# A change to a kernel

A Trainium2 kernel in Tile. Each change is traced through the code before it is run; then its result is given, and at the end why.

## The inputs

From the reference program:

~~~python
kernel_name = 'mk_perceiver_d2_seqx_r2_9e5c8c'
~~~

The reference program's inputs, by name, type and shape:

~~~text
x: float32 [8, 64, 512]
ctx_1024: float32 [8, 1601, 512]
mask_BxS2_bf1: bool [8, 1601]
L0_xattn_Wq: float32 [1024, 512]
L0_xattn_Wkv: float32 [2048, 512]
L0_xattn_Wout: float32 [512, 1024]
L0_xattn_b_out: float32 [512]
L0_attn_q_w: float32 [1024, 512]
L0_attn_k_w: float32 [256, 512]
L0_attn_v_w: float32 [256, 512]
L0_attn_o_w: float32 [512, 1024]
L0_attn_dw_r: float32 [512, 1, 7]
L0_attn_pw_r: float32 [512, 512]
L0_attn_dw_i: float32 [512, 1, 7]
L0_attn_pw_i: float32 [512, 512]
L0_attn_gate_w: float32 [512, 512]
L0_attn_alpha_raw: float32 [1]
L0_ffn_W_proj: float32 [512, 512]
L0_ffn_b_proj: float32 [512]
L0_ffn_W_gate: float32 [512, 8]
L0_ffn_W1: float32 [8, 512, 2048]
L0_ffn_b1: float32 [8, 2048]
L0_ffn_ln1_g: float32 [8, 2048]
L0_ffn_ln1_b: float32 [8, 2048]
L0_ffn_W2: float32 [8, 2048, 512]
L0_ffn_b2: float32 [8, 512]
L0_ffn_ln_g: float32 [512]
L0_ffn_ln_b: float32 [512]
L1_xattn_Wq: float32 [512, 512]
L1_xattn_bq: float32 [512]
L1_xattn_Wk: float32 [512, 512]
L1_xattn_bk: float32 [512]
L1_xattn_Wv: float32 [512, 512]
L1_xattn_bv: float32 [512]
L1_xattn_Wp: float32 [512, 512]
L1_xattn_bp: float32 [512]
L1_xattn_q_gamma: float32 [32]
L1_xattn_q_beta: float32 [32]
L1_xattn_k_gamma: float32 [32]
L1_xattn_k_beta: float32 [32]
L1_attn_Wq: float32 [512, 512]
L1_attn_Wk: float32 [512, 512]
L1_attn_Wv: float32 [512, 512]
L1_attn_u: float32 [16, 32]
L1_attn_v: float32 [16, 32]
L1_attn_Wo: float32 [512, 512]
L1_attn_bo: float32 [512]
L1_ffn_w1: float32 [2048, 512]
L1_ffn_b1: float32 [2048]
L1_ffn_w2: float32 [512, 2048]
L1_ffn_b2: float32 [512]
~~~

## The kernel

This version passes the check below. Parts that the changes do not touch are left out, as marked.

~~~python
import functools
from contextlib import ExitStack
import numpy as np
import concourse.bass as bass
import concourse.tile as tile
from concourse import mybir
from concourse.bass import ds, ts
from concourse.masks import make_identity
F32 = mybir.dt.float32
BF16 = mybir.dt.bfloat16
U8 = mybir.dt.uint8
U32 = mybir.dt.uint32
# ... lines 13 to 15 left out
PSUM = bass.MemoryType.PSUM
DRAM = bass.MemoryType.DRAM
P = 128
B, S, D = 8, 64, 512
NT = B * S // P
DC = D // P
# ... lines 22 to 28 left out
class Ctx:
    def __init__(self, tc, pool):
# ... lines 31 to 33 left out
        self.ident = pool.tile([P, P], F32, tag="ident", name="ident")
# ... lines 35 to 37 left out
    def copy(self, out, in_):
        self.turn += 1
        if self.turn % 2:
            self.nc.vector.tensor_copy(out, in_)
        else:
            self.nc.scalar.copy(out, in_)
# ... lines 44 to 60 left out
    def normalizer(self, pool, x, known=None):
        _, mv, rstd = known or self.statistics(pool, x)
# ... lines 63 to 89 left out
NK = len(KT)
# ... lines 91 to 93 left out
NPAIR = LAST // 2
# ... lines 95 to 102 left out
def l0_xattn(K, x, d, ternary):
    tc, nc = K.tc, K.nc
    with ExitStack() as es:
        wp = es.enter_context(tc.tile_pool(name="a_w", bufs=1))
        cp = es.enter_context(tc.tile_pool(name="a_ctx", bufs=NPAIR))
# ... lines 108 to 121 left out
        zp = es.enter_context(tc.tile_pool(name="a_z", bufs=1))
# ... lines 123 to 171 left out
        def piece(shape, name):
            return zp.tile([P, 1024], F32, tag="piece", name=name, bufs=2).rearrange(
                "p (a b) -> p a b", b=shape[-1]
            )
        REST = (NT - 1) * P
        def columns_of(norm, n):
            xnT = zp.tile([P, DC, REST], F32, tag="xnT", name="xnT")
            for t in range(n):
                xn = zp.tile([P, D], F32, tag="xn", name="xn")
                norm(t, xn)
                ps = ps_m.tile([P, DC, P], F32, tag="mm", name="xt_ps")
                for c in range(DC):
                    nc.tensor.transpose(ps[:, c, :], xn[:, ts(c, P)], K.ident)
                K.copy(xnT[:, :, ts(t, P)], ps)
            return xnT
        def keys_side(pair, c, wk, qT):
            for h in range(2):
                nc.tensor.matmul(
                    pair[h], lhsT=wk[ds(h * H2, H2), ts(c, P)], rhs=qT[ds(h * H2, H2), :], start=True, stop=True
                )
        def keys_side_of_rest(xnT):
            for g in range(NG):
# ... lines 194 to 197 left out
                ps = ps_m.tile([P, HALF], F32, tag="mm", name="q_ps")[:, :REST]
# ... lines 199 to 203 left out
                for c in range(DC):
                    pair = [ps_m.tile([P, HALF], F32, tag="mm", name="qk_ps")[:, :REST] for _ in range(2)]
                    keys_side(pair, c, w[:, 1, :], qT)
                    stage = zp.tile([P, B - 2, 2, S], F32, tag="stage", name="stage", bufs=2)
                    for h in range(2):
                        K.copy(stage[:, :, h, :], pair[h].rearrange("p (b q) -> p b q", q=S))
# ... lines 210 to 215 left out
        def some(n):
            for _ in range(n):
# ... lines 218 to 233 left out
        m8 = wp.tile([B * NK, P], U8, tag="m8", name="m8")
        m32 = wp.tile([B * NK, P], F32, tag="m32", name="m32")
# ... lines 236 to 238 left out
        place = [tp.tile([P, 4, 3, QH], F32, tag="pt", name="stage").rearrange("p a b q -> p (a b q)") for _ in range(2)]
        qk = wp.tile([P, DC, HALF], F32, tag="qk", name="qk")
        qT = piece([NG, P], "qT")
        def keys_side_of_first(j):
            n = j + 1
            for i in range(NG // 2):
                g = j * (NG // 2) + i
                pair = [(ps_m.tile([P, DC, 2, S], F32, tag="mm", name="qk_ps") if j else bank([P, DC, 2, S], "qk_ps")) for _ in range(2)]
                for c in range(DC):
                    keys_side([ps[:, c].rearrange("p b q -> p (b q)") for ps in pair], c, wk[:, g, :], qT[:, g, :])
                k, at = divmod((0, 4)[j] + n * i, 6)
                stage = place[k][:, ds(at * DC * P, n * DC * P)].rearrange("p (b c h q) -> p b c h q", b=n, c=DC, h=2)
                for h in range(2):
                    if j:
                        K.copy(stage[:, :, :, h, :], pair[h].rearrange("p c b q -> p b c q"))
                    else:
                        K.copy(qk[:, :, ds(g * P + h * S, S)], pair[h][:, :, 0, :])
                        K.copy(stage[:, 0, :, h, :], pair[h][:, :, 1, :])
# ... lines 257 to 261 left out
        for j in range(2):
# ... lines 263 to 273 left out
            if j == 0:
                for _ in keys_side_of_first(0):
# ... lines 276 to 279 left out
        ps = ps_m.tile([P, B * NK], F32, tag="mm", name="m_ps")
        nc.tensor.transpose(ps, m32, K.ident[: B * NK, : B * NK])
        nc.vector.tensor_scalar(
            bias.rearrange("p b k -> p (b k)"), ps, 1.0, -MASKED, ALU.subtract, ALU.mult
# ... lines 284 to 289 left out
                ternary.scales(ps_m.tile([P, 16], F32, tag="mm", name="w_ps"), ones[:, 0:1])
# ... lines 291 to 293 left out
        class Run:
            def __init__(self):
                self.before = None
            def add(self, mul, take):
# ... lines 298 to 322 left out
            def fourth(self):
                if self.before:
                    mul, take, x_, _ = self.before
# ... lines 326 to 331 left out
        class Scores:
# ... lines 333 to 335 left out
            def keep(self, out, ps):
                nc.scalar.copy(out, ps)
            p1 = u2 = p5 = keep
            def sum(self, j, n, ps, other):
                nc.vector.scalar_tensor_tensor(
                    self.s[:, self.k + j, ts(n, QH)], ps, self.bias[j], other, ALU.add, ALU.add
# ... lines 342 to 352 left out
        def scores(b, qkt, ctxT):
# ... lines 354 to 356 left out
            right = {
# ... lines 358 to 360 left out
            ps = ps_m.tile([P, HALF], F32, tag="mm", name="s_ps")
# ... lines 362 to 365 left out
            for i in range(NPAIR):
                def mul(ps, n, start, i=i):
                    for e in range(2):
                        nc.tensor.matmul(
                            ps,
                            lhsT=ctxT[i][:, Quarters.LEFT[n], ts(e, P)],
                            rhs=right[n][:, e, :],
# ... lines 373 to 376 left out
                run.add(mul, Scores(s, m, b, i))
# ... lines 378 to 380 left out
        def top_of(m):
            ps = ps_m.tile([P, 4, P], F32, tag="mm", name="m_ps")
            for i in range(4):
                nc.tensor.transpose(ps[:, i, :], m[:, ts(i, P)], K.ident)
            top = tp.tile([P, 4], F32, tag="top", name="top")
            nc.vector.tensor_reduce(top, ps, AX.X, ALU.max)
            ps = ps_m.tile([P, HALF], F32, tag="mm", name="top_ps")
            for i in range(4):
                nc.tensor.matmul(
                    ps[:, ts(i, P)], lhsT=top[:, i : i + 1].to_broadcast([P, P]), rhs=K.ident, start=True, stop=True
                )
            return ps
        def softmax(s, top):
            parts = []
            for k in (LAST, *range(0, LAST, 2)):
                n = min(2, NK - k)
                nc.vector.tensor_sub(s[:, k : k + n], s[:, k : k + n], top.unsqueeze(1).to_broadcast([P, n, HALF]))
# ... lines 398 to 413 left out
        class Mixed:
# ... lines 415 to 418 left out
            def keep(self, out, ps, h, n):
                if self.first:
                    nc.scalar.copy(out, ps)
# ... lines 422 to 427 left out
            def p5(self, out, ps):
                if self.first:
                    w = ps_m.tile([P, HALF], F32, tag="mm", name="w_ps")[:, :QH]
                    self.tail(w, 1, 1, True)
                    nc.scalar.copy(out, w)
# ... lines 433 to 445 left out
            def c21(self, ps):
                if self.first:
                    self.tail(ps, 1, 0, False)
                    nc.scalar.copy(self.of(1, 0), ps)
                else:
                    nc.vector.tensor_add(self.of(1, 0), ps, self.of(1, 0))
        def attend(half, s, soft, ctx, o):
# ... lines 453 to 457 left out
            for part, right in enumerate(parts):
                pairs = range(3 * part, 3 * part + 3)
                for m in range(2):
                    def mul(ps, n, start, m=m, pairs=pairs, right=right):
                        for i, pair in enumerate(pairs):
                            nc.tensor.matmul(
                                ps,
                                lhsT=ctx[pair][:, Quarters.LEFT[n], ts(m, P)],
                                rhs=right[n][:, i, :],
# ... lines 467 to 479 left out
                    run.add(mul, Mixed(a, m, part == 0, tail))
                    some(2 * part)
# ... lines 482 to 484 left out
            sums = ps_m.tile([P, NG // 2, S], F32, tag="mm", name="sum_ps")
            for h in range(2):
                nc.tensor.matmul(sums[ds(h * H2, H2)], lhsT=ones, rhs=total4[:, :, h, :], start=True, stop=True)
            rs = tp.tile([P, NG // 2, S], F32, tag="rs", name="rs", bufs=1)
            nc.vector.reciprocal(rs, sums)
            ps = ps_m.tile([P, NG // 2, S], F32, tag="mm", name="v_ps")
            for g in range(NG // 2):
                for c in range(DC):
                    for h in range(2):
                        nc.tensor.matmul(
                            ps[ds(h * H2, H2), g, :],
                            lhsT=wvT[:, c, ds(g * P + h * H2, H2)],
# ... lines 497 to 501 left out
        def project_out(t, o):
            ps = ps_m.tile([P, D], F32, tag="mm", name="o_ps")
            for k in range(0, NG, 3):
                n = min(3, NG - k)
                w = cp.tile([P, 7, QH], F32, tag="pair", name="wo")[:, :6, :]
# ... lines 507 to 511 left out
                nc.sync.dma_start(w, d["L0x_Wo"][ds(k * P, n * P), :].rearrange("(g p) n -> p g n", p=P))
# ... lines 513 to 515 left out
                        ps, lhsT=o[:, g].rearrange("p b q -> p (b q)"), rhs=w[:, i, :], start=g == 0, stop=g == NG - 1
                    )
            nc.vector.tensor_add(x[:, t, :], x[:, t, :], bo)
            nc.vector.tensor_add(x[:, t, :], x[:, t, :], ps)
        o = tp.tile([P, NG, 2, S], F32, tag="o", name="o", bufs=1)
        before = None
        for step in range(2 * B + 1):
            if step < 2 * B:
                b, half = divmod(step, 2)
                if step:
                    now, ctxT = queries_of(b, half), load_columns(b)
                    if half == 0:
                        nc.sync.dma_start(
                            ctxT_tail[:, :, :TAIL], d["ctxT"][b, :, LAST * P :].rearrange("(c p) n -> p c n", p=P)
                        )
                s, m = scores(b, now, ctxT)
                top = top_of(m)
                if step == 1:
                    between = keys_side_of_rest(columns_of(norm_rest, NT - 1))
            if before:
                b0, half0 = divmod(step - 1, 2)
                attend(half0, *before, load_rows(b0), o[:, :, b0 % 2, :])
                if half0 and b0 + 1 < B:
                    nc.sync.dma_start(ctx_tail[:TAIL], d["ctx"][b0 + 1, LAST * P :, :])
            if step < 2 * B:
                before = s, softmax(s, top)
            aside(step)
            if step == 3:
                some(5 * NG)
            if step and step % 4 == 0:
                project_out(step // 4 - 1, o)
                if step < 2 * B:
                    o = tp.tile([P, NG, 2, S], F32, tag="o", name="o", bufs=1)
NLOW = 4
NHIGH = 29
KS = 7
PADL = NHIGH + KS - 1
def fourier_constants():
    n = np.arange(S)
    f = np.arange(S // 2 + 1)
    ang = 2 * np.pi * ((f[:, None] * n[None, :]) % S) / S
    fwd = np.stack([np.cos(ang), -np.sin(ang)])
    w = np.where((f == 0) | (f == S // 2), 1.0, 2.0)[:, None] / S
# ... lines 559 to 577 stand in the diff
        for part in range(2):
            low[b, :, b, part] = fwd[part, :NLOW].T
            ilow[b, part, :, b] = inv[part, :NLOW]
    group = np.arange(64) // NLOW
# ... lines 582 to 591 stand in the diff
    }
    return {k: v.astype(np.float32) for k, v in f32.items()}
# ... lines 594 to 624 stand in the diff
        xl = bp.tile([64, D], F32, tag="xl", name="xl")
        ps = pm.tile([P, D], F32, tag="mm", name="xl_ps")
# ... lines 627 to 640 stand in the diff
        for g in range(NG):
            for c in range(DC):
                nc.tensor.matmul(
                    ps[:, g, :], lhsT=qw[:, c, ts(g, P)], rhs=xlT[:, c, :], start=c == 0, stop=c == DC - 1
                )
# ... lines 646 to 651 stand in the diff
            for c in range(DC):
                nc.tensor.matmul(
# ... lines 654 to 684 stand in the diff
        pT = bp.tile([P, 4, P], F32, tag="pT", name="pT")
        ps = pm.tile([P, 4, P], F32, tag="mm", name="pT_ps")
# ... lines 687 to 696 stand in the diff
                ps[:64],
                lhsT=pT[:, n // 2, ds(64 * (n % 2), 64)],
                rhs=ow[:, n // 2, n % 2, :],
                start=n == 0,
# ... lines 701 to 708 stand in the diff
                src = xc[:, c, part].rearrange("p t b l -> p (t b) l")
                for j in range(KS):
                    w = dw[:, c, part, j : j + 1]
                    if j == 0:
                        nc.vector.tensor_scalar_mul(y, src[:, :, ds(j, NHIGH)], w)
# ... lines 714 to 755 stand in the diff
    shape = list(s.shape)
    m = pool.tile([P, NG], F32, tag="sm_m", name="sm_m")
    rs = pool.tile([P, NG], F32, tag="sm_rs", name="sm_rs")
    nc.vector.tensor_reduce(m, s, AX.X, ALU.max)
    nc.vector.tensor_sub(s, s, m.unsqueeze(2).to_broadcast(shape))
    nc.scalar.activation(s, s, AF.Exp)
    nc.vector.tensor_reduce(m, s, AX.X, ALU.add)
    nc.vector.reciprocal(rs, m)
    return rs
def pairs_attend(K, pool, psum, s, rs, vs, e, shared):
    nc = K.nc
    pT = pool.tile([64, NG, P], F32, tag="pa_pT", name="pa_pT")
    for g in range(0, NG, 4):
        ps = psum.tile([P, 4, P], F32, tag="mm", name="pa_t")
        for i in range(4):
            nc.tensor.transpose(ps[:64, i, :], s[:, g + i, :], K.ident)
        K.copy(pT[:, ds(g, 4), :], ps[:64])
    o = pool.tile([P, NG, e], F32, tag="pa_o", name="pa_o")
    ps = psum.tile([P, NG, 64], F32, tag="mm", name="pa_ps")
    for g in range(NG):
        nc.tensor.matmul(ps[:, g, :], lhsT=pT[:, g, :], rhs=vs[g], start=True, stop=True)
    own_heads(K, o, ps, rs, e, shared)
    return o
def own_heads(K, o, ps, rs, e, shared=False):
    if shared:
        K.nc.vector.tensor_mul(o, ps, rs.unsqueeze(2).to_broadcast([P, NG, e]))
        return
    for h in range(2):
        r = ds(64 * h, 64)
        K.nc.vector.tensor_mul(
            o[r], ps[r, :, ds(e * h, e)], rs[r].unsqueeze(2).to_broadcast([64, NG, e])
        )
E_ = 8
HID = 2048
CAP = 128
def routing_constants():
    i = np.arange(P)
    return {
        "c_before": (i[:, None] < i[None, :]).astype(np.float32),
        "c_slot": np.broadcast_to(i.astype(np.float32), (P, P)),
        "c_zero": np.zeros((P, D), np.float32),
        "c_order": np.broadcast_to((E_ - np.arange(E_)).astype(np.float32), (P, NT, E_)),
    }
# ... lines 799 to 801 left out
        self.K, self.pool, self.d = K, pool, d
        self.more = None
# ... lines 804 to 827 left out
def l0_ffn(K, x, d, experts, slots, done, ahead):
    tc, nc = K.tc, K.nc
    with ExitStack() as es:
        wp = es.enter_context(tc.tile_pool(name="c_w", bufs=1))
        bp = es.enter_context(tc.tile_pool(name="c_b", bufs=1))
        lp = es.enter_context(tc.tile_pool(name="c_l", bufs=2))
        experts.more = es.enter_context(tc.tile_pool(name="c_m", bufs=experts.MORE))
        ph = es.enter_context(tc.tile_pool(name="c_psh", bufs=4, space=PSUM))
        pt = es.enter_context(tc.tile_pool(name="c_pst", bufs=2, space=PSUM))
        pm = es.enter_context(tc.tile_pool(name="c_psm", bufs=2, space=PSUM))
        def weight(name, shape, src):
            t = wp.tile(shape, F32, tag=name, name=name)
            nc.scalar.dma_start(t, src)
            return t
        wg = experts.wg
        bpj = weight("L0f_bp", [P, D], bcast_rows(d["L0f_bp"]))
        before = weight("c_before", [P, P], d["c_before"])
        slot = weight("c_slot", [P, P], d["c_slot"])
        order = weight("c_order", [P, NT, E_], d["c_order"])
        g1 = weight("L0f_g1", [P, E_, 16], d["L0f_g1"])
        be1 = weight("L0f_be1", [P, E_, 16], d["L0f_be1"])
        lg = weight("L0f_lg", [P, D], bcast_rows(d["L0f_lg"]))
        lb = weight("L0f_lb", [P, D], bcast_rows(d["L0f_lb"]))
        ones = wp.tile([P, P], F32, tag="ones", name="ones")
        nc.gpsimd.memset(ones, 1.0)
        xf = bp.tile([P, NT, D], F32, tag="xf", name="xf")
        key = bp.tile([P, NT], F32, tag="key", name="key")
        index = bp.tile([P, NT], U32, tag="index", name="index")
        with tc.tile_pool(name="c_q", bufs=1) as qp:
            wpj = experts.wpj
            xn = qp.tile([P, NT, D], F32, tag="xn", name="xn")
            xT = qp.tile([P, DC, B * S], F32, tag="xT", name="xT")
            K.layernorm(lp, x, xn)
            K.tokens_to_columns(pt, "t", xn, xT)
            for t in range(NT):
                ps = pm.tile([P, D], F32, tag="mm", name="xf_ps")
# ... lines 864 to 866 left out
            xfT = qp.tile([P, DC, B * S], F32, tag="xT", name="xfT")
            K.tokens_to_columns(pt, "t", xf, xfT)
            logit = qp.tile([P, NT, E_], F32, tag="logit", name="logit")
            ps = pm.tile([P, NT, E_], F32, tag="mm", name="logit_ps")
# ... lines 871 to 877 left out
            wide = top.unsqueeze(2).to_broadcast([P, NT, E_])
            one = qp.tile([P, NT, E_], F32, tag="one", name="one")
            nc.vector.tensor_reduce(top, logit, AX.X, ALU.max)
            nc.vector.tensor_tensor(one, logit, wide, ALU.is_equal)
            nc.vector.tensor_mul(one, one, order)
            nc.vector.tensor_reduce(top, one, AX.X, ALU.max)
            nc.vector.tensor_tensor(one, one, wide, ALU.is_equal)
            ps = pm.tile([P, NT * E_], F32, tag="mm", name="rank_ps")
            earlier = qp.tile([P, NT, E_], F32, tag="earlier", name="earlier")
# ... lines 887 to 894 left out
            nc.vector.tensor_reduce(place_in, rank, AX.X, ALU.add)
            nc.vector.tensor_scalar(top, top, -float(CAP), float(CAP * E_), ALU.mult, ALU.add)
            nc.vector.tensor_add(key, top, place_in)
            nc.vector.tensor_scalar(place_in, place_in, float(CAP), float(2 * CAP * E_), ALU.is_ge, ALU.mult)
# ... lines 899 to 905 left out
        rp = es.enter_context(tc.tile_pool(name="c_r", bufs=2))
        for t in range(NT):
            nc.gpsimd.tensor_add(x[:, t, :], x[:, t, :], lb)
        def gather(e):
            b1 = rp.tile([P, HID], F32, tag="b1", name="b1")
            b2 = rp.tile([P, D], F32, tag="b2", name="b2")
            nc.scalar.dma_start(b1, bcast_rows(d["L0f_b1"][e]))
            nc.scalar.dma_start(b2, bcast_rows(d["L0f_b2"][e]))
            tok = rp.tile([P, DC, CAP], F32, tag="tok", name="tok")
            ps = pm.tile([P, DC, CAP], F32, tag="mm", name="tok_ps")
            rows = rp.tile([P, NT, P], F32, tag="rows", name="rows")
            if e > 1:
                nc.scalar.dma_start(rows, slots[ts(e, CAP), :].rearrange("p (c n) -> p c n", n=P))
                for c in range(DC):
                    nc.tensor.transpose(ps[:, c, :], rows[:, c, :], K.ident)
            else:
                for t in range(NT):
                    nc.vector.tensor_scalar(
                        rows[:, t, :], slot, float(CAP * e), key[:, t : t + 1], ALU.add, ALU.is_equal
# ... lines 925 to 932 left out
        class Hidden:
            def __init__(self, e, got):
                self.e, (self.tok, self.b1, self.b2) = e, got
                self.w1, self.w2 = experts.held.pop(e)
                self.h = rp.tile([P, HID], F32, tag="h", name="h")
                self.st = rp.tile([P, 4, 6], F32, tag="st", name="st")
                self.hT = rp.tile([P, 16, CAP], F32, tag="hT", name="hT")
            def block(self, n):
                h = self.h[:, ts(n, 512)]
                ps = ph.tile([P, 512], F32, tag="h", name="h_ps")
# ... lines 943 to 948 left out
            def norm(self):
                mv = rp.tile([P, 2], F32, tag="mv", name="mv")
                var = rp.tile([P, 1], F32, tag="var", name="var")
                rstd = rp.tile([P, 1], F32, tag="rstd", name="rstd")
                nc.vector.bn_aggr(mv, self.st.rearrange("p n s -> p (n s)"))
                K.rsqrt(rstd, mv[:, 1:2], 1.0, EPS, var)
                nc.vector.tensor_scalar(self.h, self.h, mv[:, 0:1], rstd, ALU.subtract, ALU.mult)
            def turn(self, n):
                ps = pt.tile([P, 4, CAP], F32, tag="t", name="hT_ps")
                for i in range(4):
                    f = 4 * n + i
                    nc.tensor.transpose(ps[:, i, :], self.h[:, ts(f, P)], K.ident)
                    nc.scalar.activation(
                        self.hT[:, f, :], ps[:, i, :], AF.Gelu,
                        bias=be1[:, self.e, f : f + 1], scale=g1[:, self.e, f : f + 1],
                    )
            def out(self):
                ps = pm.tile([P, D], F32, tag="mm", name="oe_ps")
# ... lines 967 to 970 left out
                oe = rp.tile([P, D], F32, tag="oe", name="oe")
# ... lines 972 to 974 left out
        now, after = Hidden(0, gather(0)), gather(1)
# ... lines 976 to 997 left out
        o = bp.tile([P, NT, D], F32, tag="xf", name="o")
# ... lines 999 to 1005 left out
        for t in range(NT):
            _, mv, rstd = K.statistics(lp, o[:, t : t + 1, :], functools.partial(K.root, lp))
            nc.vector.scalar_tensor_tensor(o[:, t, :], o[:, t, :], mv[:, 0, 0:1], lg, ALU.subtract, ALU.mult)
            nc.vector.scalar_tensor_tensor(x[:, t, :], o[:, t, :], rstd[:, 0:1], x[:, t, :], ALU.mult, ALU.add)
DH = 32
def center_weights(K, pool, w, name):
    nc = K.nc
    for c in range(w.shape[1]):
        m = pool.tile([P, 16], F32, tag=name, name=name)
        w3 = w[:, c, :].rearrange("p (h e) -> p h e", e=DH)
        nc.vector.tensor_reduce(m, w3, AX.X, ALU.add)
        nc.vector.tensor_scalar_mul(m, m, 1.0 / DH)
        nc.vector.tensor_sub(w3, w3, m.unsqueeze(2).to_broadcast([P, 16, DH]))
class Ahead:
    def __init__(self, K, d, keys, queries):
        self.K, self.d, self.pool, self.queries = K, d, keys, queries
    def load(self):
        nc, d = self.K.nc, self.d
        def weight(pool, name, shape, src):
            t = pool.tile(shape, F32, tag=name, name=name)
            nc.sync.dma_start(t, src)
            return t
        def chunks(src):
            return src.rearrange("(c p) n -> p c n", p=P)
        self.wk = weight(self.pool, "L1x_WkT", [P, DC, D], chunks(d["L1x_WkT"]))
        self.bk = weight(self.pool, "L1x_bk", [P, DC], d["L1x_bk"])
        self.across = weight(self.pool, "c_center", [P, P], d["c_center"])
        self.wq = weight(self.queries, "L1x_WqT", [P, DC, D], chunks(d["L1x_WqT"]))
        self.bq = weight(self.queries, "L1x_bq", [P, D], bcast_rows(d["L1x_bq"]))
        self.ctxT = [
            weight(self.queries, f"ctxT{i}", [P, DC, n], chunks(d["ctxT"][0, :, k0 : k0 + n])) for i, (k0, n) in enumerate(CK[:2])
        ]
    def center(self):
        for w in self.wk, self.wq, self.bq.unsqueeze(1):
            center_weights(self.K, self.pool, w, "mean")
def scale_heads(K, pool, y):
# ... lines 1042 to 1047 left out
    nc.vector.tensor_reduce(v, sq.rearrange("p (h e) -> p h e", e=DH), AX.X, ALU.add)
    K.root(pool, r, v, 1.0 / DH, EPS, v)
    nc.vector.tensor_mul(y3, y3, r.unsqueeze(2).to_broadcast([P, 16, DH]))
CK = [(0, 384), (384, 384), (768, 384), (1152, NKV - 1152)]
def l1_xattn(K, x, d, ahead, queries_done, in_last):
    tc, nc = K.tc, K.nc
    NK = len(KT)
    with ExitStack() as es:
        ep = es.enter_context(tc.tile_pool(name="d_e", bufs=1))
        cp = es.enter_context(tc.tile_pool(name="d_c", bufs=5))
        qp = es.enter_context(tc.tile_pool(name="d_sq", bufs=4))
        vp = es.enter_context(tc.tile_pool(name="d_v", bufs=1))
        wp = es.enter_context(tc.tile_pool(name="d_w", bufs=1))
        rp = es.enter_context(tc.tile_pool(name="d_r", bufs=3))
        ps_s = es.enter_context(tc.tile_pool(name="d_ps_s", bufs=3, space=PSUM))
        ps_t = es.enter_context(tc.tile_pool(name="d_ps_t", bufs=2, space=PSUM))
        ps_m = es.enter_context(tc.tile_pool(name="d_ps_m", bufs=2, space=PSUM))
        ps_a = es.enter_context(tc.tile_pool(name="d_ps_a", bufs=1, space=PSUM))
        def weight(pool, name, shape, src):
            t = pool.tile(shape, F32, tag=name, name=name)
            nc.sync.dma_start(t, src)
            return t
        def chunked(pool, name):
            return weight(pool, name, [P, DC, D], d[name].rearrange("(c p) n -> p c n", p=P))
        def place():
            return cp.tile([P, DC, CK[-1][1]], F32, tag="ctxT", name="ctxT")
# ... lines 1074 to 1079 left out
        ctxT = [place() for _ in range(4)]
# ... lines 1081 to 1083 left out
        sel = weight(wp, "c_heads", [P, 64], d["c_heads"])
        past = weight(wp, "c_past", [P, 1], d["c_past"])
        wv = chunked(vp, "L1x_WvT")
        ln = weight(wp, "L1x_ln", [P, 4], d["L1x_ln"])
        bv = weight(wp, "L1x_bv", [P, DC], d["L1x_bv"])
        qb = wp.tile([P, DC, B, 2, S], F32, tag="qb", name="qb")
        wo = chunked(wp, "L1x_Wp")
        bo = weight(wp, "L1x_bp", [P, D], bcast_rows(d["L1x_bp"]))
# ... lines 1092 to 1102 left out
        ps = ps_t.tile([P, DC], F32, tag="t", name="bk_ps")
        nc.tensor.matmul(ps, lhsT=ahead.across, rhs=bk, start=True, stop=True)
        nc.vector.tensor_copy(bk, ps)
        def project_keys(ctxT, c, r):
            sums = None
            for i, (k0, n) in enumerate(CK):
                ps = ps_m.tile([P, D], F32, tag="mm", name="k_ps")
# ... lines 1110 to 1114 left out
                nc.scalar.activation(kT[c][:, ds(k0, n)], ps[:, :n], AF.Identity, bias=bk[:, c : c + 1], scale=1.0)
# ... lines 1116 to 1123 left out
        def deviations():
            for sq, g, r in pending:
                n = CK[2 * g + 1][1]
                ps = ps_t.tile([P, D], F32, tag="t", name="sum_ps")
                for j in range(2):
                    m = CK[2 * g + j][1]
                    nc.tensor.matmul(ps[ds(64 * j, 64), :m], lhsT=sel, rhs=sq[j][:, :m], start=True, stop=True)
                rows = last_sums if g else rp.tile([P, 384], F32, tag="sums", name="sums", bufs=2)
                nc.scalar.copy(rows[:, :384], ps[:, :384])
                if n > 384:
                    nc.scalar.copy(rows[64:, 384:n], ps[64:, 384:n])
                tiles = 4 if g else 3
                ps = ps_t.tile([P, 4, 68], F32, tag="t", name="sumT_ps")
                for t in range(tiles):
                    nc.tensor.transpose(ps[:, t, :], rows[:68, ts(t, P)], K.ident[:68, :68])
                for j in range(2):
                    at, n = 3 * (2 * g + j), tiles if j else 3
                    nc.vector.tensor_scalar(
                        r[:, at : at + n, :], ps[:, :n, ds(64 * j, 4)], 1.0 / DH, EPS, ALU.mult, ALU.add
                    )
                at, n = 6 * g, tiles + 3
# ... lines 1145 to 1148 left out
        def new_r():
            return rp.tile([P, NK, 4], F32, tag="r", name="r", bufs=8)
# ... lines 1151 to 1154 left out
        ps = ps_m.tile([P, D], F32, tag="mm", name="bo_ps")
# ... lines 1156 to 1160 left out
        with tc.tile_pool(name="d_q", bufs=1) as tq, tc.tile_pool(name="d_l", bufs=2) as lp:
            wq, bq = ahead.wq, ahead.bq
            xn = tq.tile([P, NT, D], F32, tag="xn", name="xn")
# ... lines 1164 to 1169 left out
                ps = ps_m.tile([P, D], F32, tag="mm", name="q_ps")
# ... lines 1171 to 1192 left out
        def project_values(ctxT, k):
            i = min(k // 3, 3)
            k0, kn = KT[k]
            at = k0 - CK[i][0]
            ps = ps_m.tile([P, D], F32, tag="mm", name="v_ps")
# ... lines 1198 to 1267 left out
            ps = ps_m.tile([P, D], F32, tag="mm", name="out_ps")
# ... lines 1269 to 1328 left out
def positions():
    pos = np.arange(S - 1, -1, -1, dtype=np.float32)
    inv = (1.0 / 10000.0 ** (np.arange(0, DH, 2, dtype=np.float32) / np.float32(DH))).astype(np.float32)
    ang = (pos[:, None] * inv[None, :]).astype(np.float64)
    r = np.concatenate([np.sin(ang), np.cos(ang)], axis=-1).astype(np.float32)
    of = np.arange(P) // DH % 2
# ... lines 1335 to 1338 left out
class TernaryWeights:
    PIECES = 16
    def __init__(self, K, pool, memory, d):
# ... lines 1342 to 1344 left out
        self.part = pool.tile([P, 2, 8], F32, tag="wpart", name="wpart")
# ... lines 1346 to 1400 left out
def l1_tail(K, x, d, w, known):
    tc, nc = K.tc, K.nc
    FIRST = NT - 1
    with ExitStack() as es:
        ep = es.enter_context(tc.tile_pool(name="e_e", bufs=1, reuse_waits="tile"))
        wp = es.enter_context(tc.tile_pool(name="e_w", bufs=1, reuse_waits="tile"))
        rp = es.enter_context(tc.tile_pool(name="e_r", bufs=2))
        dp = es.enter_context(tc.tile_pool(name="e_d", bufs=1, space=DRAM))
        pe = es.enter_context(tc.tile_pool(name="e_pse", bufs=3, space=PSUM))
        pm = es.enter_context(tc.tile_pool(name="e_psm", bufs=3, space=PSUM))
# ... lines 1411 to 1420 left out
        def weight(pool, name, shape, src):
            t = pool.tile(shape, F32, tag=name, name=name)
            nc.sync.dma_start(t, src)
            return t
        def chunked(t, name):
            t = t.rearrange("p (c n) -> p c n", n=D)
            nc.sync.dma_start(t, d[name].rearrange("(c p) n -> p c n", p=P))
            return t
# ... lines 1429 to 1436 left out
        class Group:
# ... lines 1438 to 1441 left out
            def turn(self):
                for i, t in enumerate(self.tiles):
                    xn = ep.tile([P, D], F32, tag="xn", name="xn")
# ... lines 1445 to 1534 left out
                ps = psum.tile([P, D], F32, tag=tag, name="v_ps")
# ... lines 1536 to 1541 left out
        def probabilities(t):
# ... lines 1543 to 1549 left out
            wide = m.unsqueeze(2).to_broadcast([P, 16, S])
# ... lines 1551 to 1560 left out
                ps = pm.tile([P, D], F32, tag="mm", name="pT_ps")
# ... lines 1562 to 1565 left out
        def attend(t, pT):
            o = [
                pm.tile([P, D], F32, tag="mm", name="o_ps").rearrange("p (c h q) -> p c h q", c=DC, h=2)
# ... lines 1569 to 1589 left out
            ps = pm.tile([P, D], F32, tag="mm", name="out_ps")
# ... lines 1591 to 1650 left out
            ps = pm.tile([P, D], F32, tag="mm", name="o2_ps")
# ... lines 1652 to 1682 left out
def program(tc, d):
    nc = tc.nc
    with tc.tile_pool(name="const", bufs=1) as cp, tc.tile_pool(name="memory", bufs=1, space=DRAM) as memory:
        K = Ctx(tc, cp)
# ... lines 1687 to 1691 left out
        with tc.tile_pool(name="experts", bufs=4) as ep:
# ... lines 1693 to 1701 left out
            ahead = Ahead(
                K, d,
                keys.enter_context(tc.tile_pool(name="keys", bufs=1, side="right")),
                queries.enter_context(tc.tile_pool(name="queries", bufs=1, side="right")),
# ... lines 1706 to 1708 left out
        with tc.tile_pool(name="early", bufs=NT - 1) as sp:
# ... lines 1710 to 1717 left out
def layout(i):
    wkv = i["L0_xattn_Wkv"]
    kw = i["L0_attn_k_w"].reshape(4, 1, 64, D)
    dw = np.stack([i["L0_attn_dw_r"][:, 0], i["L0_attn_dw_i"][:, 0]], 1)
# ... lines 1722 to 1796 left out
~~~

## The check

Each version is built for the chip and then run in the instruction-level simulator with its race detector on. The run must end, and the outputs must be finite and agree with the reference within bounds. A version can fail by a data race, a semaphore race, a deadlock, NaN or inf, wrong values, a read of memory that it has not written, or a refusal by the build. The simulator fills memory that was never written with NaN and refuses most reads of bytes that still belong to an earlier tile. Tile gives a tile its slot at its first write; tiles of one tag take their slots in the order in which the code first writes them, while other ready work may be reordered; a deadlock over slots is found when the kernel is built.

## Change 1, to the kernel above

~~~diff
--- before.py
+++ after.py
@@ -559,19 +559,17 @@
     inv = np.stack([w * np.cos(ang), -w * np.sin(ang)])
     inv[1, 0] = inv[1, S // 2] = 0.0
     conv = np.zeros((2, S, 2, 2, PADL))
-    high = np.zeros((2, S, 2, 64))
-    ihigh = np.zeros((2, 64, 2, S))
-    mean = np.zeros((2, S, 2))
-    spread = np.zeros((NT, 2, NT, 2, 64))
+    ihigh = np.zeros((2, 2, 64, 2, S))
+    mix = np.zeros((2, S, 2, S))
+    spread = np.zeros((NT, 2, NT, 64))
     for b in range(2):
         at = slice(b * NHIGH, (b + 1) * NHIGH)
         for part in range(2):
             conv[b, :, part, b, KS - 1 :] = fwd[part, NLOW:].T
-            high[b, :, part, at] = fwd[part, NLOW:].T
-            ihigh[part, at, b, :] = inv[part, NLOW:]
-            for t in range(NT):
-                spread[t, b, t, part, at] = 1.0
-        mean[b, :, b] = 1.0 / S
+            ihigh[:, part, at, b, :] = inv[part, NLOW:]
+            mix[b, :, b, :] += fwd[part, NLOW:].T @ inv[part, NLOW:]
+        for t in range(NT):
+            spread[t, b, t, at] = 1.0
     low = np.zeros((B, S, B, 2, NLOW))
     ilow = np.zeros((B, 2, NLOW, B, S))
     for b in range(B):
@@ -582,10 +580,9 @@
     apart = np.where(group[:, None] == group[None, :], 0.0, -FMAX)
     f32 = {
         "c_conv": conv.reshape(P, 4 * PADL),
-        "c_high": high.reshape(P, P),
-        "c_ihigh": ihigh.reshape(P, P),
-        "c_mean": mean.reshape(P, 2),
-        "c_spread": spread.reshape(B, NT * P),
+        "c_mix": mix.reshape(P, P),
+        "c_ihigh": ihigh.transpose(0, 2, 1, 3, 4).reshape(P, 2 * P),
+        "c_spread": spread.reshape(B, NT * 64),
         "c_low": low.reshape(NT, P, 64),
         "c_ilow": ilow.reshape(64, B * S),
         "c_apart": np.concatenate([apart, apart]),
@@ -594,31 +591,35 @@
 def l0_attn(K, x, d, after_loads):
     tc, nc = K.tc, K.nc
     with ExitStack() as es:
-        wp = es.enter_context(tc.tile_pool(name="b_w", bufs=1))
-        bp = es.enter_context(tc.tile_pool(name="b_b", bufs=1))
-        rp = es.enter_context(tc.tile_pool(name="b_r", bufs=2))
-        pm = es.enter_context(tc.tile_pool(name="b_ps", bufs=6, space=PSUM))
-        def weight(name, shape, src):
-            t = wp.tile(shape, F32, tag=name, name=name)
+        cp = es.enter_context(tc.tile_pool(name="b_c", bufs=1, side="right", reuse_waits="tile"))
+        wp = es.enter_context(tc.tile_pool(name="b_w", bufs=1, reuse_waits="tile"))
+        bp = es.enter_context(tc.tile_pool(name="b_b", bufs=1, reuse_waits="tile"))
+        rp = es.enter_context(tc.tile_pool(name="b_r", bufs=2, reuse_waits="tile"))
+        pm = es.enter_context(tc.tile_pool(name="b_ps", bufs=4, space=PSUM))
+        ph = es.enter_context(tc.tile_pool(name="b_psh", bufs=4, space=PSUM))
+        def weight(pool, name, shape, src):
+            t = pool.tile(shape, F32, tag=name, name=name)
             nc.sync.dma_start(t, src)
             return t
         def const(name):
             a = d[name]
-            return weight(name, list(a.shape), a)
+            return weight(cp, name, list(a.shape), a)
         def chunked(name):
             a = d[name]
-            return weight(name, [P, DC, a.shape[1]], a.rearrange("(c p) n -> p c n", p=P))
-        low = weight("c_low", [P, NT, 64], d["c_low"].rearrange("t p n -> p t n"))
-        conv, high, mean, spread = const("c_conv"), const("c_high"), const("c_mean"), const("c_spread")
-        dw = weight("L0a_dw", [P, DC, 2, KS], d["L0a_dw"])
+            return weight(wp, name, [P, DC, a.shape[1]], a.rearrange("(c p) n -> p c n", p=P))
+        low = weight(cp, "c_low", [P, NT, 64], d["c_low"].rearrange("t p n -> p t n"))
+        conv = const("c_conv")
+        dw = weight(cp, "L0a_dw", [P, DC, 2, KS], d["L0a_dw"])
         qw, kw, vw = chunked("L0a_qwT"), chunked("L0a_kwT"), chunked("L0a_vwT")
-        apart, ilow, ihigh = const("c_apart"), const("c_ilow"), const("c_ihigh")
+        apart, spread = const("c_apart"), const("c_spread")
+        gw = chunked("L0a_gwT")
+        alpha = cp.tile([64, 2], F32, tag="alpha", name="alpha")
+        raw = cp.tile([64, 1], F32, tag="alpha_raw", name="alpha_raw")
+        nc.sync.dma_start(raw, d["L0a_alpha"].unsqueeze(0).partition_broadcast(64))
+        ow = weight(wp, "L0a_ow", [P, 4, 2, D], d["L0a_ow"].rearrange("c h p n -> p c h n"))
         pw = [chunked("L0a_pwrT"), chunked("L0a_pwiT")]
-        gw = chunked("L0a_gwT")
-        ow = weight("L0a_ow", [P, 4, 2, D], d["L0a_ow"].rearrange("c h p n -> p c h n"))
-        alpha = wp.tile([64, 2], F32, tag="alpha", name="alpha")
-        raw = wp.tile([64, 1], F32, tag="alpha_raw", name="alpha_raw")
-        nc.sync.dma_start(raw, d["L0a_alpha"].unsqueeze(0).partition_broadcast(64))
+        mix, ilow = const("c_mix"), const("c_ilow")
+        ihigh = weight(cp, "c_ihigh", [P, 2, P], d["c_ihigh"].rearrange("p (r n) -> p r n", r=2))
         after_loads()
         xn = bp.tile([P, NT, D], F32, tag="xn", name="xn")
         K.layernorm(rp, x, xn)
@@ -627,14 +628,31 @@
         for t in range(NT):
             nc.tensor.matmul(ps[:64], lhsT=low[:, t, :], rhs=xn[:, t, :], start=t == 0, stop=t == NT - 1)
         nc.vector.tensor_copy(xl, ps[:64])
+        wide = [P, DC * 2 * NT * 2 * PADL]
+        xc = bp.tile(wide, F32, tag="xc", name="xc").rearrange(
+            "p (c r t b l) -> p c r t b l", c=DC, r=2, t=NT, b=2
+        )
+        def channels(c):
+            for t in range(NT):
+                ps = pm.tile([P, 2, 2, 2, PADL], F32, tag="mm", name="xc_ps")
+                for i in range(2):
+                    nc.tensor.matmul(
+                        ps[:, i].rearrange("p r b l -> p (r b l)"),
+                        lhsT=xn[:, t, ts(c + i, P)],
+                        rhs=conv,
+                        start=True,
+                        stop=True,
+                    )
+                for i in range(2):
+                    K.copy(xc[:, c + i, :, t], ps[:, i])
+        channels(0)
         xlT = bp.tile([P, DC, 64], F32, tag="xlT", name="xlT")
         ps = pm.tile([P, DC, 64], F32, tag="mm", name="xlT_ps")
         for c in range(DC):
-            for t in range(NT):
-                nc.tensor.matmul(
-                    ps[:, c, :], lhsT=xn[:, t, ts(c, P)], rhs=low[:, t, :], start=t == 0, stop=t == NT - 1
-                )
+            nc.tensor.transpose(ps[:, c, :], xl[:, ts(c, P)], K.ident[:64, :64])
         nc.vector.tensor_copy(xlT, ps)
+        mT = bp.tile([P, DC, B], F32, tag="mT", name="mT")
+        nc.vector.tensor_scalar_mul(mT, xlT.rearrange("p c (b k) -> p c b k", b=B)[:, :, :, 0], 1.0 / S)
         qb = bp.tile([P, NG, P], F32, tag="qb", name="qb")
         nc.gpsimd.memset(qb, 0.0)
         ps = pm.tile([P, NG, 64], F32, tag="mm", name="q_ps")
@@ -646,6 +664,7 @@
         for h in range(2):
             r = ds(64 * h, 64)
             nc.scalar.mul(qb[r, :, ds(64 * h, 64)], ps[r], 64**-0.5)
+        channels(2)
         kT = bp.tile([P, 4, 64], F32, tag="kT", name="kT")
         ps = pm.tile([P, 4, 64], F32, tag="mm", name="k_ps")
         for g in range(4):
@@ -654,31 +673,26 @@
                     ps[:, g, :], lhsT=kw[:, c, ts(g, P)], rhs=xlT[:, c, :], start=c == 0, stop=c == DC - 1
                 )
         nc.vector.tensor_copy(kT, ps)
-        v = bp.tile([64, 256], F32, tag="v", name="v")
-        ps = pm.tile([P, 256], F32, tag="mm", name="v_ps")
-        for c in range(DC):
-            nc.tensor.matmul(ps[:64], lhsT=xlT[:, c, :], rhs=vw[:, c, :], start=c == 0, stop=c == DC - 1)
-        nc.vector.tensor_copy(v, ps[:64])
-        xc = bp.tile([P, DC, 2, NT, 2, PADL], F32, tag="xc", name="xc")
-        for t in range(NT):
-            for c in range(0, DC, 2):
-                ps = pm.tile([P, 2, 2, 2, PADL], F32, tag="mm", name="xc_ps")
-                for i in range(2):
-                    nc.tensor.matmul(
-                        ps[:, i].rearrange("p r b l -> p (r b l)"),
-                        lhsT=xn[:, t, ts(c + i, P)],
-                        rhs=conv,
-                        start=True,
-                        stop=True,
-                    )
-                for i in range(2):
-                    K.copy(xc[:, c + i, :, t], ps[:, i])
         s = bp.tile([P, NG, 64], F32, tag="s", name="s")
         ps = pm.tile([P, NG, 64], F32, tag="mm", name="s_ps")
         for g in range(NG):
             nc.tensor.matmul(ps[:, g, :], lhsT=qb[:, g, :], rhs=kT[:, g // 2, :], start=True, stop=True)
         nc.vector.tensor_add(s, ps, apart.unsqueeze(1).to_broadcast([P, NG, 64]))
         rs = softmax_rows(K, rp, s)
+        v = bp.tile([64, 256], F32, tag="v", name="v")
+        ps = pm.tile([P, 256], F32, tag="mm", name="v_ps")
+        for c in range(DC):
+            nc.tensor.matmul(ps[:64], lhsT=xlT[:, c, :], rhs=vw[:, c, :], start=c == 0, stop=c == DC - 1)
+        nc.vector.tensor_copy(v, ps[:64])
+        gates = bp.tile([B, D], F32, tag="gates", name="gates")
+        ps = pm.tile([P, D], F32, tag="mm", name="g_ps")
+        for c in range(DC):
+            nc.tensor.matmul(ps[:B], lhsT=mT[:, c, :], rhs=gw[:, c, :], start=c == 0, stop=c == DC - 1)
+        nc.scalar.activation(gates, ps[:B], AF.Sigmoid)
+        nc.scalar.activation(alpha[:, 0:1], raw, AF.Sigmoid)
+        nc.vector.tensor_scalar(alpha[:, 1:2], alpha[:, 0:1], -1.0, 1.0, ALU.mult, ALU.add)
+        fused = bp.tile([64, D], F32, tag="fused", name="fused")
+        nc.vector.tensor_scalar_mul(fused, xl, alpha[:, 1:2])
         p = pairs_attend(
             K, bp, pm, s, rs, [v[:, ds(64 * (g // 2), 64)] for g in range(NG)], 64, shared=True
         )
@@ -687,10 +701,6 @@
         for i in range(4):
             nc.tensor.transpose(ps[:, i, :], p[:, ts(i, 2), :].rearrange("p g e -> p (g e)"), K.ident)
         nc.vector.tensor_copy(pT, ps)
-        nc.scalar.activation(alpha[:, 0:1], raw, AF.Sigmoid)
-        nc.vector.tensor_scalar(alpha[:, 1:2], alpha[:, 0:1], -1.0, 1.0, ALU.mult, ALU.add)
-        fused = bp.tile([64, D], F32, tag="fused", name="fused")
-        nc.vector.tensor_scalar_mul(fused, xl, alpha[:, 1:2])
         ps = pm.tile([P, D], F32, tag="mm", name="a_ps")
         for n in range(8):
             nc.tensor.matmul(
@@ -701,8 +711,9 @@
                 stop=n == 7,
             )
         nc.vector.scalar_tensor_tensor(fused, ps[:64], alpha[:, 0:1], fused, ALU.mult, ALU.add)
-        z = bp.tile([P, DC, NT, 2, 64], F32, tag="z", name="z")
-        nc.gpsimd.memset(z, 0.0)
+        z = bp.tile([P, DC, 2, NT, 64], F32, tag="z", name="z")
+        nc.gpsimd.memset(z.rearrange("p c r t n -> p (c r t) n")[:, :, 2 * NHIGH :], 0.0)
+        hs = [[ph.tile([P, D], F32, tag="h", name="h_ps") for _ in range(2)] for _ in range(2)]
         for c in range(DC):
             for part in range(2):
                 y = rp.tile([P, B, NHIGH], F32, tag="y", name="y")
@@ -714,42 +725,33 @@
                     else:
                         nc.vector.scalar_tensor_tensor(y, src[:, :, ds(j, NHIGH)], w, y, ALU.mult, ALU.add)
                 nc.scalar.activation(
-                    z[:, c, :, part, : 2 * NHIGH], y.rearrange("p (t b) l -> p t (b l)", b=2), AF.Gelu
+                    z[:, c, part, :, : 2 * NHIGH], y.rearrange("p (t b) l -> p t (b l)", b=2), AF.Gelu
                 )
-        mT = bp.tile([P, DC, B], F32, tag="mT", name="mT")
-        ps = pm.tile([P, DC, B], F32, tag="mm", name="mT_ps")
-        for c in range(DC):
-            for t in range(NT):
-                nc.tensor.matmul(ps[:, c, ts(t, 2)], lhsT=xn[:, t, ts(c, P)], rhs=mean, start=True, stop=True)
-        nc.vector.tensor_copy(mT, ps)
-        gates = bp.tile([B, D], F32, tag="gates", name="gates")
-        ps = pm.tile([P, D], F32, tag="mm", name="g_ps")
-        for c in range(DC):
-            nc.tensor.matmul(ps[:B], lhsT=mT[:, c, :], rhs=gw[:, c, :], start=c == 0, stop=c == DC - 1)
-        nc.scalar.activation(gates, ps[:B], AF.Sigmoid)
-        for t in range(NT):
-            gate = rp.tile([P, D], F32, tag="gate", name="gate")
-            ps = pm.tile([P, D], F32, tag="mm", name="gate_ps")
-            nc.tensor.matmul(ps, lhsT=spread[:, ts(t, P)], rhs=gates, start=True, stop=True)
-            nc.scalar.copy(gate, ps)
-            ps = pm.tile([P, D], F32, tag="mm", name="h_ps")
-            for part in range(2):
-                for c in range(DC):
+                for u in range(2):
                     nc.tensor.matmul(
-                        ps[ds(64 * part, 64)],
-                        lhsT=z[:, c, t, part, :],
+                        hs[u][part],
+                        lhsT=z[:, c, part, ts(u, 2), :].rearrange("p t n -> p (t n)"),
                         rhs=pw[part][:, c, :],
                         start=c == 0,
                         stop=c == DC - 1,
                     )
-            a = rp.tile([P, D], F32, tag="a", name="a")
-            nc.vector.tensor_mul(a, ps, gate)
-            ps = pm.tile([P, D], F32, tag="mm", name="xh_ps")
-            nc.tensor.matmul(ps, lhsT=high, rhs=xn[:, t, :], start=True, stop=True)
-            nc.vector.tensor_add(a, ps, a)
+        a = bp.tile(wide, F32, tag="xc", name="a")[:, : 4 * D].rearrange("p (u r n) -> p u r n", u=2, r=2)
+        for u in range(2):
+            gate = rp.tile([P, D], F32, tag="gate", name="gate")
+            ps = pm.tile([P, D], F32, tag="mm", name="gate_ps")
+            nc.tensor.matmul(ps, lhsT=spread[:, ts(u, P)], rhs=gates, start=True, stop=True)
+            nc.scalar.copy(gate, ps)
+            for part in range(2):
+                nc.vector.tensor_mul(a[:, u, part, :], hs[u][part], gate)
+        for t in range(NT):
             ps = pm.tile([P, D], F32, tag="mm", name="y_ps")
-            nc.tensor.matmul(ps, lhsT=ilow[:, ts(t, P)], rhs=fused, start=True, stop=False)
-            nc.tensor.matmul(ps, lhsT=ihigh, rhs=a, start=False, stop=True)
+            r = ds(64 * (t % 2), 64)
+            nc.tensor.matmul(ps, lhsT=mix, rhs=xn[:, t, :], start=True, stop=False)
+            nc.tensor.matmul(ps, lhsT=ilow[:, ts(t, P)], rhs=fused, start=False, stop=False)
+            for part in range(2):
+                nc.tensor.matmul(
+                    ps, lhsT=ihigh[r, part, :], rhs=a[r, t // 2, part, :], start=False, stop=part == 1
+                )
             nc.vector.tensor_add(x[:, t, :], x[:, t, :], ps)
 def softmax_rows(K, pool, s):
     nc = K.nc
~~~

### Trace

1. The hunks, in order.
- Constants: `high` and `mean` go; `mix` is new; `ihigh` is doubled over a new leading axis; `spread` loses its part axis.
- Dictionary: `c_mix` [128,128], `c_ihigh` [128,256], `c_spread` [8,256].
- Pools: new `b_c` (`side="right"`); `reuse_waits="tile"` on four SBUF pools; PSUM `b_ps` 6→4, new `b_psh` with 4; loads reordered.
- `xc` is allocated flat; `channels(0)` moves early; `xlT` comes from transposes of `xl`; `mT` comes from `xlT`.
- `channels(2)` follows the `qb` writes.
- `v`, `gates`, `alpha`, `fused` move between `softmax_rows` and `pairs_attend`.
- The old `alpha` and `fused` lines go.
- `z` swaps axes, partial memset; four `hs` tiles, tag "h".
- `hs` matmuls inside the convolution loop; `a` takes tag "xc"; the final group has four matmuls.

2. Sizes. NT = 8·64/128 = 4, DC = 4, PADL = 29+7−1 = 35, and 2·NHIGH = 58. `wide` is 4·2·4·2·35 = 2240 floats, and `a` uses 4·512 = 2048 of them. `xc_ps` is 280 floats and fits a bank. PSUM: the largest "mm" tile is 512 floats (`NG` is 8 by the 8 matmuls of `a_ps` and `kT[:, g // 2, :]` over 4), so 4 + 4 = 8 banks, the whole of PSUM. Are other PSUM pools open? The printed lines of `program` show none, and `l0_ffn` and `l1_xattn` each open 8 banks from it. SBUF demand falls: `a` loses its two `rp` slots and `high` is replaced by `mix` of equal size. `side="right"` and `reuse_waits="tile"` are arguments already used in `program` and `l1_tail`. The split between the two sides cannot be summed, as most of lines 1687 to 1717 are left out.

3. Transposes into `xlT_ps`. The input `xl[:, ts(c, P)]` is [64,128], the identity [64,64], the output `ps[:, c, :]` [128,64] fp32. `nc.vector.tensor_copy(xl, ps[:64])` writes all of `xl` first. Before, xlT[d, n] = Σ xn[p,d]·low[p,n], which is xl[n,d] transposed, so the values agree. Four transposes share one bank and none accumulates.

4. Is `mT` still the mean? `low` is (B,S,B,2,NLOW), so column n = 8b + 4·part + f. With `b=B`, k has 8 entries and k=0 is part 0, f=0, where cos 0 = 1. That column is the sum over the 64 rows of batch b, and 1/S makes it the mean. The old column `ts(t, 2)` gave batch 2t+b, the same order. The operand is a strided SBUF read on VectorE, after `tensor_copy(xlT, ps)`.

5. `channels`. Call 0 writes c = 0, 1 and call 2 writes c = 2, 3, each for t = 0..3, so all of `xc` is written before the convolution reads `xc[:, c, part]`. The view "p c r t b l" equals the old shape. `K.copy` alternates VectorE and ScalarE on one bank; both read one tile, and Tile serializes two engines on a bank within a tile.

6. Does "mm" run out with 4 slots? Each "mm" tile is read out within a few lines of its write. Order of first writes: xl_ps, 4 xc_ps, xlT_ps, q_ps, 4 xc_ps, k_ps, s_ps, v_ps, g_ps, 2 pa_t, pa_ps, pT_ps, a_ps, 2 gate_ps, 4 y_ps. In each case the reader needs only tiles written earlier in this list, so no slot waits on a later one. The four `hs` tiles take the four "h" slots once.

7. Does `a` deadlock on tag "xc", `bufs=1`? Its first write, `tensor_mul(a[:, u, part, :], hs[u][part], gate)`, waits for the release of `xc`. The last reader of `xc` is the j=6 step at c=3, part=1, which needs nothing from `a`. No line reads `xc` afterwards, and `a` is fully written for u, part in {0,1}² before the final loop.

8. `z`. The memset covers columns 58..63 of all 32 rows (c r t); the activation covers 0..57 for each (c, part), over all t. Together every byte is written. `z[:, c, part, ts(u, 2), :]` merges (t n) contiguously into 128 columns. Row m of `hs[u][part]` is tile 2u + m//64, entry m%64. Each `hs` tile has its own bank, with `start=c == 0` and `stop` at c=3, so the interleaved groups do not clear each other's bits.

9. Gates. `spread` (NT,2,NT,64) reshapes to row 2t+b, column 64t+n. `ts(u, P)` covers tiles 2u and 2u+1, matching the rows of `hs[u]`. Rows 58..63 and 122..127 get gate 0 and h 0, finite. `tensor_mul` has one PSUM input.

10. Algebra. Old: Σ_part inv^T (fwd·xn + gate·h). The first term has matrix [s_in, s_out] = Σ fwd[part,4:]^T @ inv[part,4:] per batch, which is `mix` used as `lhsT`. `ihigh[:, part, at, b, :]` takes (29,64) by broadcast; the transpose gives (copy, row, part, b, s), so partition 64·copy+row holds [part, 128]. For t=0: r=0..63, u=0, tile 0. For t=1: r=64..127, u=0, tile 1. For t=3: r=64..127, u=1, tile 3. Both operands start at the same partition. The indices agree.

11. The final group: do row tiles collide in `y_ps`? The Trainium skill, PSUM — Partial Sum Buffer, says different row tiles must not write one bank at once, and that two writes from different row tiles of one tiling mode raise a collision; Tile gives two TensorE instructions queue order only. Row ranges per matmul:
- `mix`: K=128, partitions 0..127.
- `ilow[:, ts(t, P)]` with `fused`: `c_ilow` is [64, 512], `fused` is [64, D], so K=64 on partitions 0..63.
- `ihigh[r, part, :]` with `a[r, ...]`: K=64 on `r`.

For t=0 and t=2, `r` is 0..63, the same row tile as `ilow`. For t=1 and t=3, `r` is `ds(64, 64)`: the `ilow` matmul in row tile 0 is directly followed by a matmul in row tile 64, both with 64 rows, both writing all 128 partitions and 512 columns of the same `ps`. The Trainium skill, TensorE: Matmul & The Clock Gate, states that matmuls in distinct row groups run concurrently, starting a few ns apart. Does a wait separate them? The `ihigh` matmul waits on VectorE's write of `a`, which does not imply that the `ilow` matmul has completed, and t=0 has already waited for the same u=0 writes. No line orders them. The old group paired K=64 with K=128, never two disjoint row tiles; `keys_side` puts its two row tiles into separate tiles `pair[h]`.

12. Remaining places. `gw`, `raw` and `spread` are loaded before their readers. `alpha[:, 0:1]` is written before `alpha[:, 1:2]`, and `fused` before its update. The moved sigmoids change only table loads.

13. Weighing. Shapes, coverage, slots and values close in steps 2 to 10. The one open fault is step 11: at t=1, two matmuls from row tiles 0 and 64 write one PSUM bank with only queue order between them. The build could refuse first over placement, which the printed lines do not show. The forecast is a PSUM bank conflict in `y_ps` at t=1.

Verdict before the run: it fails with a data race (chance of passing: 17 in 100).

### Result

The version failed with a data race.

~~~text
PsumBankConflict: PSUM bank conflict (core 0): PE WRITE(y_ps_9550) and the earlier PE WRITE(y_ps_9550) both use PSUM bank 2, partitions 0-31, and nothing orders them: the earlier instruction is PE instruction #3934 and engine PE is only synchronized with PE instructions through #3927. PSUM collision: two Tensor Engine matmuls from different row tiles (stationary operands at SBUF partitions 0 and 64, tiling mode 64x128) write the same PSUM bank quadrant (partitions 0-127 and 0-127) without ordering. The PE array runs different row tiles of one tiling mode concurrently; on trn2 this is NRT error 1004 (PSUM_COLLISION) at 4 or more fp32 columns per matmul and silently wrong sums at 1-2 columns.
Prior Instruction I-9552 :  PE Matmult out=[dt.float32@y_ps_9550_set:[[512, 128], [1, 512]]] in=[dt.float32@fused_9394_set:[[512, 64], [1, 512]], dt.float32@c_ilow_9181_set+128:[[512, 64], [1, 128]]] start_tensor_calc=False stop_tensor_calc=False tile_size=(64, 128) tile_position=(0, 0) 
Current Instruction I-9553 :  PE Matmult out=[dt.float32@y_ps_9550_set:[[512, 128], [1, 512]]] in=[dt.float32@a_9531_set+143360:[[2240, 64], [1, 512]], dt.float32@c_ihigh_9183_set+16384:[[256, 64], [1, 128]]] start_tensor_calc=False stop_tensor_calc=False tile_size=(64, 128) tile_position=(64, 0) 
~~~

## Trying a fix

Step 11 of the trace found this fault: I-9552 is the `ilow` matmul (K=64, tile_position (0, 0)) and I-9553 the first `ihigh` matmul at t=1 (tile_position (64, 0)), both into `y_ps`, bank 2. A full-height `ilow` contraction, padded with zero rows, leaves only one 64-row tile position per group.

~~~diff
--- before.py
+++ after.py
@@ -585,5 +585,5 @@
         "c_spread": spread.reshape(B, NT * 64),
         "c_low": low.reshape(NT, P, 64),
-        "c_ilow": ilow.reshape(64, B * S),
+        "c_ilow": np.concatenate([ilow.reshape(64, B * S), np.zeros((64, B * S))]),
         "c_apart": np.concatenate([apart, apart]),
     }
@@ -692,6 +692,7 @@
         nc.scalar.activation(alpha[:, 0:1], raw, AF.Sigmoid)
         nc.vector.tensor_scalar(alpha[:, 1:2], alpha[:, 0:1], -1.0, 1.0, ALU.mult, ALU.add)
-        fused = bp.tile([64, D], F32, tag="fused", name="fused")
-        nc.vector.tensor_scalar_mul(fused, xl, alpha[:, 1:2])
+        fused = bp.tile([P, D], F32, tag="fused", name="fused")
+        nc.gpsimd.memset(fused[64:], 0.0)
+        nc.vector.tensor_scalar_mul(fused[:64], xl, alpha[:, 1:2])
         p = pairs_attend(
             K, bp, pm, s, rs, [v[:, ds(64 * (g // 2), 64)] for g in range(NG)], 64, shared=True
@@ -711,5 +712,5 @@
                 stop=n == 7,
             )
-        nc.vector.scalar_tensor_tensor(fused, ps[:64], alpha[:, 0:1], fused, ALU.mult, ALU.add)
+        nc.vector.scalar_tensor_tensor(fused[:64], ps[:64], alpha[:, 0:1], fused[:64], ALU.mult, ALU.add)
         z = bp.tile([P, DC, 2, NT, 64], F32, tag="z", name="z")
         nc.gpsimd.memset(z.rearrange("p c r t n -> p (c r t) n")[:, :, 2 * NHIGH :], 0.0)
~~~

`mix` and `ilow` now both contract over 128 rows, and the two `ihigh` matmuls of one `t` share a row tile, so no `y_ps` bank sees two row tiles of one mode. The extra rows of `c_ilow` and `fused` are zero and written, and add no bytes per partition. The remaining risks are a left-out line that fixes the shape of `c_ilow`, and a later fault that the first one hid. A pass is likely. Chance of passing: 86 in 100.

The patched version passed the check.

The run confirms that the repair holds in the simulator; the patched version was not run on a chip. The patch cures the fault: at odd `t` the `ilow` matmul no longer sits in another 64-row tile than `ihigh`. It adds no wait between the matmuls into `y_ps` and keeps the change whole, at the price of one `memset` and a `c_ilow` constant of twice the rows. No other printed place needs the same repair.

## Why change 1 failed

The rule comes from the Trainium skill, PSUM — Partial Sum Buffer: two row tiles of one tiling mode must not write one bank × quadrant unordered. In the original kernel the 64-row `ilow` matmul was followed by a 128-row `ihigh`, so no second 64-row tile wrote that bank.

On a chip the fault would do harm: the same page measures error 1004 at 4 or more fp32 columns, and these matmuls write 512.

The trace in hindsight. Step 11 decided it: it listed the row range of each matmul into `y_ps` and named the `ilow` and `ihigh` pair at t=1. Step 2 rested on left-out lines for other open PSUM pools and for the SBUF split between the two sides. The result settles the doubt of step 13: the build accepted the kernel. The failing run stopped before values were compared, but the patched version keeps the lines of steps 3 to 10, the order of first writes in steps 6 and 7 included, and its pass supports them in the simulator only. The trace named no second fault, and the patched run showed none.

To carry over. When a change slices a matmul's operands by partition (such as `ds(64 * (t % 2), 64)`), list the row count and start partition of every matmul that writes the same PSUM tile, for each loop trip. Two of one tiling mode from different row tiles whose outputs share a 32-partition quadrant of one bank need, for instance, separate PSUM tiles, a wait or an explicit drain between them, or one of them padded with zero rows to the full height, since queue order does not separate them.
